# A change to a kernel

A Trainium2 kernel in raw Bass. Each change is traced through the code before it is run; then its result is given, and at the end why.

## The inputs

From the reference program:

~~~python
kernel_name = 'mk_decoder_postln_d2_seqx_r4_9381e5'
~~~

The reference program's inputs, by name, type and shape:

~~~text
x: float32 [2, 512, 512]
ctx_2048: float32 [2, 1024, 512]
mask_BxS2_ff1: float32 [2, 1024]
L0_attn_Wqkv: float32 [512, 1536]
L0_attn_bqkv: float32 [1536]
L0_attn_Wout: float32 [512, 512]
L0_attn_bout: float32 [512]
L0_attn_slopes: float32 [16]
L0_xattn_Wq: float32 [512, 512]
L0_xattn_bq: float32 [512]
L0_xattn_Wkv: float32 [512, 1024]
L0_xattn_bkv: float32 [1024]
L0_xattn_Wp: float32 [512, 512]
L0_xattn_bp: float32 [512]
L0_ffn_router_w: float32 [8, 512]
L0_ffn_gate_w: float32 [8, 1024, 512]
L0_ffn_up_w: float32 [8, 1024, 512]
L0_ffn_down_w: float32 [8, 512, 1024]
L1_attn_Wq: float32 [2048, 512]
L1_attn_Wk: float32 [2048, 512]
L1_attn_Wv: float32 [2048, 512]
L1_attn_Wo: float32 [512, 2048]
L1_attn_gq: float32 [128]
L1_attn_gk: float32 [128]
L1_xattn_Wq: float32 [512, 512]
L1_xattn_bq: float32 [512]
L1_xattn_Wk: float32 [512, 512]
L1_xattn_bk: float32 [512]
L1_xattn_Wv: float32 [512, 512]
L1_xattn_bv: float32 [512]
L1_xattn_Wqf: float32 [64, 32]
L1_xattn_Wkf: float32 [64, 32]
L1_xattn_Wo: float32 [512, 512]
L1_xattn_bo: float32 [512]
L1_ffn_w_gate: int8 [512, 2048]
L1_ffn_w_up: int8 [512, 2048]
L1_ffn_w_down: int8 [2048, 512]
L1_ffn_s_gate: float32 [2048]
L1_ffn_s_up: float32 [2048]
L1_ffn_s_down: float32 [512]
~~~

## The kernel

This version passes the check below. Parts that the changes do not touch are left out, as marked.

~~~python
import math
from contextlib import ExitStack
import concourse.bass as bass
from concourse import mybir
F32 = mybir.dt.float32
BF16 = mybir.dt.bfloat16
F16 = mybir.dt.float16
I16 = mybir.dt.int16
I8 = mybir.dt.int8
U32 = mybir.dt.uint32
U16 = mybir.dt.uint16
ALU = mybir.AluOpType
ACT = mybir.ActivationFunctionType
AX = mybir.AxisListType
RED = bass.bass_isa.ReduceOp
STAGES = (0, 1, 2, 3, 4, 5)
P = 128
B, S, D = 2, 512, 512
T = B * S
S2 = 1024
T2 = B * S2
DT = D // P
TT = T // P
CT = T2 // P
H = 16
HD = D // H
HG = P // HD
LN_EPS = 1e-5
KSLOTS = 2
MAGIC = 1.5 * 2.0 ** 23
ROW = D + 16
ROWS = ["l0a_bv", "l0a_bo", "l0x_bq", "l0x_bk", "l0x_bv", "l0x_bp", "l1x_bv", "l1x_bo", "l1f_sd"]
COLS = {"l0a_bq": (0, 4), "l0a_bk": (4, 4), "l1x_bq": (8, 4), "l1x_bk": (12, 4), "gq": (16, 1), "gk": (17, 1),
        "sg": (18, 16), "su": (34, 16), "mask": (50, 16)}
NCOL = 66
class Chain:
    def __init__(self, eng, sem, i=0, per=0, base=0):
        self.eng, self.sem, self.i, self.per, self.base, self.n = eng, sem, i, per, base, 0
# ... lines 39 to 46 left out
def hold(eng, sem, value, tick, by=1):
    eng.wait_ge(sem, value)
    eng.sem_inc(tick, by)
class Core:
    def __init__(self, nc, ctx, dram, out):
        self.nc, self.ctx, self.dram, self.out = nc, ctx, dram, out
        sb = lambda name, shape, dt=F32: ctx.enter_context(nc.sbuf_tensor(name, shape, dt))
        self.X = sb("X", [P, TT, D])
        self.XT = sb("XT", [P, DT, T])
        self.rows = sb("rows", [P, len(ROWS), D])
        self.slopes = sb("slopes", [P, H])
        self.cols = sb("cols", [P, NCOL])
        self.ident = sb("ident", [P, P])
        self.ident16 = sb("ident16", [P, P], BF16)
        self.ones = sb("ones", [P, P])
        self.eps = sb("eps", [P, 3])
# ... lines 63 to 65 left out
    def row(self, name):
        return self.rows[:, ROWS.index(name), :]
    def col(self, name, n=0):
        return self.cols[:, COLS[name][0] + n:COLS[name][0] + n + 1]
class Ternary:
    E, M, N = 8, 3, 4096
    Q = E * M
    RING = 3
    CH, CW = 4, 1024
    def __init__(self, nc, ctx, dram):
        self.nc = nc
        sb = lambda name, shape, dt=F32: ctx.enter_context(nc.sbuf_tensor(f"tw_{name}", shape, dt))
        sem = lambda n: nc.alloc_semaphore(f"tw_{n}")
        self.asum = sb("asum", [P, self.Q, self.CH])
        self.mean = sb("mean", [P, self.Q])
        self.scale = sb("scale", [P, self.Q])
        self.parts = nc.dram_tensor("ternary", (self.E, self.M, P, self.N), BF16, kind="Internal").ap()
        self.srcs = [dram[n].rearrange("e (k p) n -> e p k n", p=P) for n in ("l0f_g", "l0f_u", "l0f_d")]
        self.summed, self.mean_ok, self.chain, self.scaled, self.raised, self.signed, self.stored = (
            sem(n) for n in ("summed", "mean_ok", "chain", "scaled", "raised", "signed", "stored"))
        self.w_in = [sem(f"w_in{s}") for s in range(self.RING)]
        self.cleared = sem("cleared")
    def room(self, Z, junk):
        self.W = Z[:, 0:self.RING * self.N].rearrange("p (s n) -> p s n", s=self.RING)
        self.Wt = Z[:, self.RING * self.N:].bitcast(BF16)
        self.junk = junk
    def load(self, sp, q):
        if q >= self.Q:
            return
        if q >= self.RING:
            sp.wait_ge(self.signed, (q - self.RING + 1) * self.CH)
        src = self.srcs[q % self.M][q // self.M]
        dst = self.W[:, q % self.RING].rearrange("p (k n) -> p k n", k=src.shape[1])
        sp.dma_start(dst, src).then_inc(self.w_in[q % self.RING], 16)
# ... lines 100 to 111 left out
    def total(self, pe, ones, dst, q):
        if q >= self.Q:
            return
        pe.wait_ge(self.summed, (q + 1) * self.CH)
        if q >= 1:
            pe.wait_ge(self.chain, q * 2 - 1)
        self.nc.tensor.matmul(dst, ones, self.asum[:, q, :], start=True, stop=True).then_inc(self.mean_ok, 1)
    def raise_up(self, dve, src, q):
        if q >= self.Q:
            return
        V = self.nc.vector
        mean, scale = self.mean[:, q:q + 1], self.scale[:, q:q + 1]
# ... lines 124 to 133 left out
    def signs(self, act, bias, q, h):
# ... lines 135 to 138 left out
        self.nc.scalar.activation(self.Wt[:, part], self.W[:, q % self.RING, part], ACT.Sign,
                                  bias=bias).then_inc(self.signed, 1)
def stage(nc, name):
    st = ExitStack()
    sb = lambda n, shape, dt=F32: st.enter_context(nc.sbuf_tensor(f"{name}_{n}", shape, dt))
    ps = lambda n, shape, dt=F32: st.enter_context(nc.psum_tensor(f"{name}_{n}", shape, dt))
    sem = lambda n: nc.alloc_semaphore(f"{name}_{n}")
    return st, sb, ps, sem
def load_late(c, sp):
    sp.dma_start(c.rows[:], c.dram["rows"].rearrange("(o r) d -> o r d", o=1)
                 .to_broadcast([P, len(ROWS), D])).then_inc(c.rows_in, 16)
    sp.dma_start(c.X[:], c.dram["x"].rearrange("(t p) d -> p t d", p=P)).then_inc(c.late_in, 16)
def load_inputs(c):
    nc = c.nc
    st, sb, ps, sem = stage(nc, "ld")
    with st:
# ... lines 155 to 157 left out
        block = st.enter_context(nc.Block())
        @block.sync
        def _(sp):
            src = c.dram["xT"].rearrange("(k p) t -> p k t", p=P)
            sp.dma_start(c.XT[:, 0], src[:, 0]).then_inc(c.xt_in[0], 16)
        @block.gpsimd
        def _(pool):
            nc.gpsimd.memset(c.ones[:], 1.0).then_inc(filled, 1)
            nc.gpsimd.memset(c.eps[:, 0:1], LN_EPS).then_inc(filled, 1)
            nc.gpsimd.memset(c.eps[:, 1:2], MAGIC).then_inc(filled, 1)
            nc.gpsimd.memset(c.eps[:, 2:3], -MAGIC).then_inc(filled, 1)
            nc.gpsimd.memset(c.ident[:], 0.0).then_inc(filled, 1)
            pool.wait_ge(filled, 5)
            nc.gpsimd.affine_select(out=c.ident[:], in_=c.ident[:], compare_op=ALU.not_equal, fill=1.0, base=0,
# ... lines 172 to 178 stand in the diff
        xb = c.X if bias is None else sb("xb", [P, TT, D])
        tot = sb("tot", [P, TT, D]) if AT is not None or W is not None or chosen is not None else c.X
        stats = sb("stats", [P, TT, 6])
        mv = sb("mv", [P, TT, 2])
        std = sb("std", [P, TT])
        py = ps("y", [P, 4, D])
        pt = ps("t", [P, 2, DT, P])
# ... lines 186 to 191 stand in the diff
            weighted = sem("weighted")
        block = st.enter_context(nc.Block())
        if chosen is not None:
            @block.gpsimd
            def _(pool):
                for t in range(TT):
                    for k in range(2):
                        nc.gpsimd.indirect_dma_start(
                            out=got[:, k, t, :], out_offset=None, in_=c.slot_out,
                            in_offset=bass.IndirectOffsetOnAxis(ap=slot[:, k, t:t + 1], axis=0)).then_inc(gathered[t], 16)
        if bias is not None:
            @block.gpsimd
# ... lines 204 to 209 stand in the diff
                if t >= 4:
                    pe.wait_ge(summed, t - 3)
                for k in range(kt):
                    mm = nc.tensor.matmul(py[:, t % 4, :], AT[:, k, t * P:(t + 1) * P], W[:, k, :],
                                          start=(k == 0), stop=(k == kt - 1))
                mm.then_inc(y_done, 1)
# ... lines 216 to 222 stand in the diff
            for t in range(TT):
                if AT is not None:
                    product(t)
                if t >= 3 and not last:
                    turn(t - 3)
                if t % 2 and t // 2 < len(jobs):
                    tw.total(pe, c.ones[:], pM[:], jobs[t // 2] + 1)
            if not last:
                for t in range(TT - 3, TT):
                    turn(t)
        def finish(t, dve, link):
            dve.wait_ge(root, t + 1)
# ... lines 235 to 240 stand in the diff
            for t in range(TT):
                if bias is not None:
                    dve.wait_ge(biased, t + 1)
                if AT is not None:
                    dve.wait_ge(y_done, t + 1)
                if chosen is not None:
                    dve.wait_ge(gathered[t], 32)
                    nc.vector.scalar_tensor_tensor(tot[:, t, :], got[:, 0, t, :], w[:, t, 0:1], c.X[:, t, :],
                                                   ALU.mult, ALU.add).then_inc(weighted, 1)
                    dve.wait_ge(weighted, t + 1)
                    nc.vector.scalar_tensor_tensor(tot[:, t, :], got[:, 1, t, :], w[:, t, 1:2], tot[:, t, :],
                                                   ALU.mult, ALU.add).then_inc(summed, 1)
                    dve.wait_ge(summed, t + 1)
                elif tot is not c.X:
                    y = W[:, t, :] if AT is None else py[:, t % 4, :]
                    nc.vector.tensor_tensor(tot[:, t, :], y, xb[:, t, :], ALU.add).then_inc(summed, 1)
                    dve.wait_ge(summed, t + 1)
                link.did(nc.vector.bn_stats(stats[:, t, :], tot[:, t, :])).settle()
# ... lines 259 to 267 stand in the diff
        def _(act):
            def root_of(t):
                act.wait_ge(chain, aggregated(t))
# ... lines 271 to 277 stand in the diff
                if t >= lag and not last:
                    put(t - lag)
                if t < 2 * len(jobs):
                    for h in range(Ternary.CH):
                        if t % 2 == 0:
                            tw.signs(act, c.eps[:, 2:3], jobs[t // 2], h)
                        else:
                            tw.magnitudes(act, jobs[t // 2] + 2, h)
            if not last:
                if AT is None and chosen is None and tot is not c.X:
                    act.wait_ge(summed, TT)
# ... lines 289 to 292 left out
            def _(sp):
                for q in jobs:
                    tw.store(sp, q)
                    tw.load(sp, q + Ternary.RING)
        if last:
            @block.sync
            def _(sp):
                dst = c.out.rearrange("(t p) d -> p t d", p=P)
                for t in range(TT):
                    sp.wait_ge(normed, t + 1)
                    sp.dma_start(dst[:, t, :], c.X[:, t, :]).then_inc(stored, 16)
                sp.wait_ge(stored, 16 * TT)
def lightning_attention(c, last):
    nc, tw = c.nc, c.tw
    st, sb, ps, sem = stage(nc, "la")
    KT = S // P
    NS = B * DT
    with st:
        AT = sb("AT", [P, DT, T])
        Wo = sb("Wo", [P, DT, D])
        inner = ExitStack()
        isb = lambda n, shape, dt=F32: inner.enter_context(nc.sbuf_tensor(f"la_{n}", shape, dt))
        ips = lambda n, shape, dt=F32: inner.enter_context(nc.psum_tensor(f"la_{n}", shape, dt))
        with inner:
# ... lines 317 to 329 left out
            bank = ips("bank", [P, 8, D])
# ... lines 331 to 338 left out
            v_ok, v_out, q_ok, q_out, k_ok, k_out, qd_out, t_ok, kd_out, s_ok, p_out, u_ok, chain, state_out, o_ok, o_out = (
# ... lines 340 to 462 left out
            def _(act):
# ... lines 464 to 470 left out
                def take(s):
                    g, b = groups[s]
                    act.wait_ge(q_ok, s + 1)
                    nc.scalar.activation(qT[:, s % 2, :], bank[:, 0, :], ACT.Identity,
                                         bias=c.col("l0a_bq", g)).then_inc(q_out, 1)
# ... lines 476 to 550 left out
def quantise_rows(c, name, keys, W, w_in, bias, pre, heads_out, scale_out, jobs, kept=None):
    nc, tw = c.nc, c.tw
    st, sb, ps, sem = stage(nc, name)
    N = CT if keys else TT
# ... lines 555 to 557 left out
    V, vmax, vscale, VC, KS, QS, KSd, QSd, k_in, q_in = kept or [None] * 10
    with st:
# ... lines 560 to 562 left out
        hi, mid, lo = (sb(n, [P, 2, DT, 2, P], BF16) for n in ("hi", "mid", "lo"))
        rest = sb("rest", [P, 2, DT, P])
        vabs = c.XT[:, 0, :].rearrange("p (s d) -> p s d", s=2)
        pK, pV = ps("K", [P, 2, D]), ps("V", [P, 2, D])
        pT = ps("T", [P, 2, DT, P])
        pM = ps("m", [P, Ternary.CH])
        k_ok, k_out, v_ok, v_out, vabs_ok, vmaxed, chain, coded, turned, got_hi, t_out, split, lo_ok = (
            sem(n) for n in ("k_ok", "k_out", "v_ok", "v_out", "vabs_ok", "vmaxed", "chain", "coded", "turned",
                             "got_hi", "t_out", "split", "lo_ok"))
# ... lines 572 to 575 left out
        if keys:
            VQ = CT // 4
# ... lines 578 to 581 left out
        block = st.enter_context(nc.Block())
# ... lines 583 to 592 left out
            def load(n, s):
                sp.dma_start(xin[:, s], src[:, :, bass.ds(n * P, P)]).then_inc(x_in[s], 16)
# ... lines 595 to 624 left out
            def _(pool):
                def step(n, s):
                    if live(n - 2):
                        m, s, g, q = n - 2, (s - 2) % BODY, (s - 2) % BODY // 2, s % 2
                        hold(pool, t_out, m + 3, pool_ticks)
                        nc.gpsimd.tensor_tensor(rest[:, q], rest[:, q], hi[:, g, :, q], ALU.subtract).then_inc(split, 1)
                        hold(pool, split, m * 2 + 1, pool_ticks)
                        nc.gpsimd.tensor_copy(mid[:, g, :, q], rest[:, q]).then_inc(split, 1)
                        hold(pool, split, m * 2 + 2, pool_ticks)
                        nc.gpsimd.tensor_tensor(lo[:, g, :, q], rest[:, q], mid[:, g, :, q],
                                                ALU.subtract).then_inc(lo_ok, 1)
                steps(pool, step)
# ... lines 637 to 781 left out
    st, sb, ps, sem = stage(nc, "cx")
# ... lines 783 to 788 left out
        core = ExitStack()
        csb = lambda n, shape, dt=F32: core.enter_context(nc.sbuf_tensor(f"cx_{n}", shape, dt))
# ... lines 791 to 802 left out
                V, vmax = psb("V", [P, CT, D]), psb("vmax", [P, D])
# ... lines 804 to 809 left out
                    def _(sp):
                        sp.dma_start(Wq[:], c.dram["l0x_wq"].rearrange("(k p) n -> p k n", p=P)).then_inc(wq_in, 16)
                        sp.dma_start(Wkv[:], c.dram["l0x_wkv"].rearrange("(k p) n -> p k n", p=P)).then_inc(wkv_in, 16)
                    @block.vector
                    def _(dve):
                        nc.vector.memset(vmax[:], 0.0).then_inc(zeroed, 1)
# ... lines 816 to 821 left out
        AT, Wp, zero = sb("AT", [P, DT, T]), sb("Wp", [P, DT, D]), sb("zero", [P, ROW], BF16)
# ... lines 823 to 831 left out
                fsem(n) for n in ("chain", "scaled", "done", "turned", "out", "w_in"))
            block = fin.enter_context(nc.Block())
            @block.gpsimd
            def _(pool):
                nc.gpsimd.memset(zero[:], 0.0).then_inc(blank, 1)
            @block.sync
            def _(sp):
                sp.dma_start(Wp[:], c.dram["l0x_wp"].rearrange("(k p) n -> p k n", p=P)).then_inc(w_in, 16)
                sp.wait_ge(blank, 1)
                sp.dma_start(c.slot_rows.rearrange("(j p) r -> p j r", p=P),
                             zero[:].bitcast(U16).rearrange("p (o r) -> p o r", o=1)
                             .to_broadcast([P, 2 * TT + Ternary.E - 1, ROW])).then_inc(c.tw.cleared, 16)
                sp.wait_ge(w_in, 16)
# ... lines 845 to 861 left out
    def _(pe):
        for t in range(TT):
            if ready is not None:
                pe.wait_ge(ready, t + 1)
            if t >= 2:
                pe.wait_ge(out_ok, t - 1)
            for f in range(DT):
                mm = nc.tensor.transpose(pt[:, t % 2, f, :], y[:, t, f * P:(f + 1) * P], c.ident[:])
            mm.then_inc(turned, 1)
    @block.scalar
    def _(act):
        for t in range(TT):
            act.wait_ge(turned, t + 1)
            nc.scalar.copy(yT[:, :, t * P:(t + 1) * P], pt[:, t % 2]).then_inc(out_ok, 1)
# ... lines 876 to 881 left out
    st, sb, ps, sem = stage(nc, "sm")
# ... lines 883 to 890 left out
        bias = sb("bias", [P, NU])
# ... lines 892 to 899 left out
        block = st.enter_context(nc.Block())
# ... lines 901 to 1004 left out
    st, sb, ps, sem = stage(nc, "fx")
    E = Ternary.E
    NT = 2 * TT + E - 1
# ... lines 1008 to 1017 left out
        w_in, scattered = sem("w_in"), sem("scattered")
        pre = ExitStack()
# ... lines 1020 to 1043 left out
            def _(sp):
                sp.dma_start(R[:], c.dram["l0f_r"].rearrange("(k p) e -> p k e", p=P)).then_inc(r_in, 16)
                for e in range(SLOTS):
                    if e >= 1:
                        sp.wait_ge(w_in, 16 * e)
                    load_expert(sp, tw, TW, w_in, e, SLOTS)
# ... lines 1050 to 1084 left out
            def _(act):
                act.wait_ge(centred, 1)
                nc.scalar.activation(pb[:], lg[:], ACT.Exp).then_inc(powered, 1)
# ... lines 1088 to 1181 left out
    st, sb, ps, sem = stage(nc, "ex")
    E, I = Ternary.E, 2 * D
    IT = I // P
# ... lines 1185 to 1203 left out
        gu_ok, relued, squared, a_ok, chain, scaled, lifted, coded, y_ok, y_out = (
            sem(n) for n in ("gu_ok", "relued", "squared", "a_ok", "chain", "scaled", "lifted", "coded", "y_ok",
                             "y_out"))
        block = st.enter_context(nc.Block())
# ... lines 1208 to 1210 left out
            def load(n):
                if n < NT:
                    if n >= RX:
                        sp.wait_ge(gu_ok, 2 * (n - RX) + 2)
                    rows = slice(n * P, (n + 1) * P)
                    sp.dma_start(XC[:, n % RX], c.slot_rows[rows, 0:D].bitcast(BF16), transpose=True).then_inc(x_in[n % RX], 16)
                    sp.dma_start(inv3[:, n, :], c.slot_rows.bitcast(F32)[rows, D // 2:D // 2 + 2]).then_inc(x_in[n % RX], 16)
# ... lines 1218 to 1255 left out
            def down(n):
                pe.wait_ge(turned[n % 2], n // 2 * 16 + 16)
                if n >= 2:
                    pe.wait_ge(y_out, n - 1)
                for k in range(IT):
                    part = bass.ds(at[n] * (Ternary.M * Ternary.N) + (2 * Ternary.N + k * D), D)
                    mm = nc.tensor.matmul(pY[:, n % 2, :], ACT_[:, n % 2, k, :], flat[:, part],
                                          start=(k == 0), stop=(k == IT - 1))
                mm.then_inc(y_ok, 1)
# ... lines 1265 to 1362 left out
def causal_attention(c, last):
    nc = c.nc
    st, sb, ps, sem = stage(nc, "ca")
# ... lines 1366 to 1369 left out
    scale = float(HW) ** -0.5
# ... lines 1371 to 1397 left out
    with st:
        core = ExitStack()
        csb = lambda n, shape, dt=F32: core.enter_context(nc.sbuf_tensor(f"ca_{n}", shape, dt))
        cps = lambda n, shape, dt=F32: core.enter_context(nc.psum_tensor(f"ca_{n}", shape, dt))
        with core:
# ... lines 1403 to 1406 left out
            QT = c.XT[:].rearrange("p k t -> p (k t)").bitcast(BF16).rearrange("p (b x t) -> p b x t", b=B, t=S)
            V = csb("V", [P, 2, TT, D], BF16)
# ... lines 1409 to 1412 left out
            PT = csb("PT", [P, 2, 8 * QT_, P], BF16)
            A = csb("A", [P, 2, 2, HPG, S], BF16)
            ss, rt, rq = csb("ss", [P, 2, 16]), csb("rt", [P, 2, 16]), csb("rq", [P, B, 16])
# ... lines 1416 to 1418 left out
            bank = cps("bank", [P, 8, D])
# ... lines 1420 to 1425 left out
            (masked, gain, gain_row, gain_ok, xhigh, xsplit, whigh, wfirst, wchain, wsplit, proj,
             v_hi, dve_off, q_hi, squared, reduced, root, inv, rq_ok, k_hi, staged, s_ok,
             dchain, biased, e_ok, inv_s, p_hi, lo_ok, o_ok, o_hi, o_out, y_ok, y_out) = (
                core.enter_context(nc.semaphore(f"ca_{n}")) for n in names)
            ring = lambda n, k: [core.enter_context(nc.semaphore(f"ca_{n}{s}")) for s in range(k)]
# ... lines 1431 to 1442 left out
                def load(x):
                    kind, g = WSEQ[x]
                    for f in range(2):
                        n, k = x * 2 + f, f * (DT // 2)
                        src = (osrc[:, g * HPG + k:g * HPG + k + DT // 2, :] if kind == 3
                               else srcs[kind][:, k:k + DT // 2, g * D:(g + 1) * D])
                        if 2 <= n < 4:
                            sp.wait_ge(wfirst, n - 1)
                        elif n >= 4:
                            sp.wait_ge(wsplit, n - 3)
                        sp.dma_start(Wf[:, f], src).then_inc(w_in[f], 16)
# ... lines 1454 to 1646 left out
            def _(dve):
                W = nc.vector
# ... lines 1649 to 1661 left out
                wide = G[:].rearrange("p (o d) -> p o d", o=1).to_broadcast([P, HPG, HW])
# ... lines 1663 to 1711 left out
                def low(u):
# ... lines 1713 to 1750 left out
def split_parts(c, name, items, blocks):
    nc = c.nc
    st, sb, ps, sem = stage(nc, name)
    every = items + [blocks]
    with st:
        x_in = [sem(f"in{n}") for n in range(len(every))]
        high, low, cleared = sem("high"), sem("low"), sem("cleared")
        block = st.enter_context(nc.Block())
        @block.gpsimd
        def _(pool):
            nc.gpsimd.memset(blocks[0], 0.0).then_inc(cleared, 1)
            x, h, l, src = items[0]
            pool.wait_ge(high, 1)
            nc.gpsimd.tensor_tensor(l, x, h, ALU.subtract).then_inc(cleared, 1)
        @block.sync
        def _(sp):
            for n, (x, h, l, src) in enumerate(items):
                if src is not None:
                    sp.dma_start(x, src).then_inc(x_in[n], 16)
            sp.wait_ge(cleared, 1)
            for x, src in blocks[3]:
                sp.dma_start(x, src).then_inc(x_in[-1], 16)
        @block.scalar
        def _(act):
            for n, (x, h, l, src) in enumerate(every):
                if src is not None:
                    act.wait_ge(x_in[n], 16 * len(src) if n == len(items) else 16)
                nc.scalar.copy(h, x).then_inc(high, 1)
        @block.vector
        def _(dve):
            for n, (x, h, l, src) in enumerate(every):
                if n == 0:
                    continue
                dve.wait_ge(high, n + 1)
                nc.vector.tensor_tensor(l, x, h, ALU.subtract).then_inc(low, 1)
def part_product(nc, dst, xs, ws, kt):
    parts = [(p, q, k) for k in range(kt) for p, q in ((0, 0), (0, 1), (1, 0))]
    for x, (p, q, k) in enumerate(parts):
        mm = nc.tensor.matmul(dst, xs(p, k), ws(q, k), start=(x == 0), stop=(x == len(parts) - 1))
    return mm
def linear_cross_attention(c, last):
    nc = c.nc
    st, sb, ps, sem = stage(nc, "lx")
    FD = 64
    HP = H // 2
    VW = 2 * HD + 2
    with st:
        y = c.XT[:].rearrange("p k t -> p (k t)").rearrange("p (t d) -> p t d", d=D)
        core = ExitStack()
        csb = lambda n, shape, dt=F32: core.enter_context(nc.sbuf_tensor(f"lx_{n}", shape, dt))
        with core:
# ... lines 1802 to 1804 left out
            V = csb("V", [P, CT * HP * VW])
# ... lines 1806 to 1809 left out
            with proj:
                psb = lambda n, shape, dt=F32: proj.enter_context(nc.sbuf_tensor(f"lx_{n}", shape, dt))
                C = psb("C", [P, 2, DT, T2], BF16)
                X = psb("X", [P, 2, DT, T], BF16)
                W = psb("W", [P, 3, 2, DT, D], BF16)
                Wf = K[:, 0:3 * DT * D].rearrange("p (m k n) -> p m k n", m=3, k=DT)
                Cf = V[:, 0:DT * T2].rearrange("p (k t) -> p k t", k=DT)
                csrc = c.dram["ctxT"].rearrange("(k p) t -> p k t", p=P)
                split_parts(c, "lxs",
                            [(c.XT[:], X[:, 0], X[:, 1], None)]
                            + [(Wf[:, m], W[:, m, 0], W[:, m, 1], c.dram[n].rearrange("(k p) n -> p k n", p=P))
                               for m, n in enumerate(("l1x_wq", "l1x_wk", "l1x_wv"))]
                            + [(Cf[:, k], C[:, 0, k], C[:, 1, k], csrc[:, k]) for k in range(DT)],
                            (BDf, BD[:, 0], BD[:, 1],
                             [(BDf[j * HD:(j + 1) * HD, m, j * FD:(j + 1) * FD], c.dram[n])
# ... lines 1825 to 1830 stand in the diff
        with fin:
            fsem = lambda n: fin.enter_context(nc.semaphore(f"lf_{n}"))
            pt = fin.enter_context(nc.psum_tensor("lf_t", [P, 2, DT, P], F32))
            ready, turned, out_ok, w_in = fsem("ready"), fsem("turned"), fsem("out"), fsem("w_in")
            block = fin.enter_context(nc.Block())
# ... lines 1836 to 1844 stand in the diff
    NK, NQ = T2 // 512, T // 512
    NS = NK + NQ
    VT = CT // DT
    with st:
        bank = ps("bank", [P, 8, D])
        made, high, low, v_ok, v_out, ones_ok = (sem(n) for n in ("made", "high", "low", "v_ok", "v_out", "ones"))
        block = st.enter_context(nc.Block())
        flat = lambda ap: ap.rearrange("p a n -> p (a n)")
        def dst(part, x, g):
            buf, n = (KP[:, part], x) if x < NK else (Q[:, part], x - NK)
            return flat(buf[:, bass.ds(g, 1), n * 512:(n + 1) * 512])
        bias = lambda x, g: c.cols[:, bass.ds(g + COLS["l1x_bk" if x < NK else "l1x_bq"][0], 1)]
        @block.gpsimd
        def _(pool):
            nc.gpsimd.memset(Vt[:, :, :, 2 * HD:2 * HD + 2], 1.0).then_inc(ones_ok, 1)
        @block.tensor
        def _(pe):
            with pe.Fori(0, DT) as g:
                for x in range(NS):
                    pe.wait_ge(low, g * NS + (x + 1))
                    src, m, n = (C, 1, x) if x < NK else (X, 0, x - NK)
                    part_product(nc, bank[:, x, :], lambda p, k: W[:, m, p, k, bass.ds(g * P, P)],
                                 lambda q, k: src[:, q, k, n * 512:(n + 1) * 512], DT).then_inc(made, 1)
                for s in range(VT):
                    pe.wait_ge(v_out, g * VT + (s + 1))
                    part_product(nc, bank[:, NS + s % 2, :], lambda p, k: C[:, p, k, bass.ds(g * (VT * P) + s * P, P)],
                                 lambda q, k: W[:, 2, q, k, :], DT).then_inc(v_ok, 1)
        @block.scalar
        def _(act):
            with act.Fori(0, DT) as g:
                for x in range(NS):
                    act.wait_ge(made, g * NS + (x + 1))
                    nc.scalar.activation(dst(0, x, g), bank[:, x, :], ACT.Identity, bias=bias(x, g)).then_inc(high, 1)
# ... lines 1878 to 1892 left out
def linear_core(c, KP, Q, Vt, BD, y, FD, HP, VW):
    nc = c.nc
    st, sb, ps, sem = stage(nc, "lc")
    BT = S2 // P
    QB = S // P
    with st:
# ... lines 1899 to 1902 left out
        bank = ps("bank", [P, 8, D])
        f_ok, f_out, kv_ok, kv_out, zeroed, q_ok, q_out, n_ok, n_out, dchain = (
            sem(n) for n in ("f_ok", "f_out", "kv_ok", "kv_out", "zeroed", "q_ok", "q_out", "n_ok", "n_out", "dchain"))
        block = st.enter_context(nc.Block())
        flat = lambda ap: ap.rearrange("p a n -> p (a n)")
        wide = lambda b: bank[:, b, 0:4 * VW].rearrange("p (h c) -> p h c", h=4)
        @block.gpsimd
        def _(pool):
            nc.gpsimd.memset(kv[:], 0.0).then_inc(zeroed, 1)
# ... lines 1912 to 1946 left out
        def _(act):
# ... lines 1948 to 1950 left out
            with act.Fori(0, B) as b:
# ... lines 1952 to 1958 left out
                for h in range(HP):
                    act.wait_ge(q_ok, b * HP + (h + 1))
                    nc.scalar.activation(qf[:, h, :], bank[:, 6 + h % 2, :], ACT.Relu).then_inc(q_out, 1)
        @block.vector
        def _(dve):
            dve.sem_inc(f_out, 2)
            dve.sem_inc(n_out, 2)
            with dve.Fori(0, B) as b:
# ... lines 1967 to 1973 left out
                for t in range(QB):
                    dve.wait_ge(n_ok, b * QB + (t + 1 + QB))
                    for n in range(2):
                        q = b * (QB * 4) + (t * 4 + n * 2)
                        num = wide(2 * (t % 2) + n)
                        d = den[:, t % 2, 4 * n:4 * n + 4, :]
                        nc.vector.tensor_scalar(d, num[:, :, 2 * HD:2 * HD + 2], 1e-8, None, ALU.add).then_inc(dchain, 1)
                        dve.wait_ge(dchain, q + 1)
                        nc.vector.reciprocal(d, d).then_inc(dchain, 1)
                        dve.wait_ge(dchain, q + 2)
                        for j in range(2):
                            ins = nc.vector.tensor_tensor(
                                y[:, bass.ds(b * QB + t, 1), n * 256:(n + 1) * 256]
# ... lines 1987 to 2127 stand in the diff
        c.tw = Ternary(nc, ctx, dram)
        early = ExitStack()
        c.Z = early.enter_context(nc.sbuf_tensor("room", [P, Ternary.RING * Ternary.N + Ternary.N // 2], F32))
        junk = early.enter_context(nc.sbuf_tensor("tw_junk", [P, Ternary.CW], BF16))
        c.tw.room(c.Z, junk[:])
        before = nc.snapshot_sems()
        load_inputs(c)
        for n in STAGES:
            if n in (1, 3) and n != STAGES[0]:
                nc.clear_and_free_semaphores(nc.allocated_since(before))
                nc.all_engine_barrier()
            SUBLAYERS[n](c, n == STAGES[-1])
# ... lines 2140 to 2143 left out
def kernel(**inputs):
# ... lines 2145 to 2159 left out
        "cols": np.concatenate([tiles(a["L0_attn_bqkv"][:2 * D]), tiles(a["L1_xattn_bq"]), tiles(a["L1_xattn_bk"]),
                                tiles(a["L1_attn_gq"]), tiles(a["L1_attn_gk"]), tiles(a["L1_ffn_s_gate"]),
                                tiles(a["L1_ffn_s_up"]), tiles(a["mask_BxS2_ff1"])], axis=1),
# ... lines 2163 to 2173 left out
    feeds, dram = {}, {}
    for name, arr in arrays.items():
        feeds[f"in_{name}"] = np.ascontiguousarray(arr)
        dram[name] = nc.dram_tensor(f"in_{name}", arr.shape, mybir.dt.from_np(arr.dtype), kind="ExternalInput").ap()
# ... lines 2178 to 2181 left out
~~~

## The check

Each version is built for the chip and then run in the instruction-level simulator with its race detector on. The run must end, and the outputs must be finite and agree with the reference within bounds. A version can fail by a data race, a semaphore race, a deadlock, NaN or inf, wrong values, a read of memory that it has not written, or a refusal by the build. The simulator fills memory that was never written with NaN and refuses most reads of bytes that still belong to an earlier tile. The race detector takes semaphore waits and drains, with what follows from them, as order. Queue order serves between TensorE's matmuls and transposes, except in the row-tile case below; on another engine it does not order a compute instruction's write after an earlier compute instruction's read, whatever the distance. It also counts as data races, when nothing orders them, two engines on one PSUM bank and 32-partition quadrant, reads included; two matmuls from different row tiles of one tiling mode into one bank and quadrant; and two Pool instructions in which different Q7 cores both read or both write the same 16 partitions, the cores being counted from each operand's start partition. A wait on an engine's compute instruction covers its earlier compute instructions. Most reads of SBUF or PSUM bytes last written under another tensor's name are refused, padding included.

## Change 1, to the kernel above

~~~diff
--- before.py
+++ after.py
@@ -172,7 +172,7 @@
                                     pattern=[[-1, P]], channel_multiplier=1).then_inc(shaped, 1)
             pool.wait_ge(shaped, 1)
             nc.gpsimd.tensor_copy(c.ident16[:], c.ident[:]).then_inc(shaped, 1)
-def project_and_norm(c, name, AT, kt, W, bias, last=False, jobs=(), chosen=None):
+def project_and_norm(c, name, AT, kt, W, bias, last=False, jobs=(), chosen=None, ffw=None):
     nc, tw = c.nc, c.tw
     st, sb, ps, sem = stage(nc, name)
     with st:
@@ -186,6 +186,7 @@
         pM = ps("m", [P, Ternary.CH]) if jobs else None
         biased, y_done, summed, chain, root, normed, turned, xt_done, stored = (
             sem(n) for n in ("biased", "y_done", "summed", "chain", "root", "normed", "turned", "xt_done", "stored"))
+        halved = sem("halved") if ffw is not None else None
         if chosen is not None:
             got, slot, w = chosen
             gathered = [sem(f"gathered{t}") for t in range(TT)]
@@ -204,6 +205,10 @@
             def _(pool):
                 for t in range(TT):
                     nc.gpsimd.tensor_tensor(xb[:, t, :], c.X[:, t, :], bias, ALU.add).then_inc(biased, 1)
+                if ffw is not None:
+                    for m in range(2):
+                        pool.wait_ge(ffw.w_in[m], 16)
+                        nc.gpsimd.tensor_copy(ffw.W[:, m], ffw.Wi[:, m].bitcast(I8)).then_inc(ffw.cast, 1)
         @block.tensor
         def _(pe):
             def product(t):
@@ -216,7 +221,7 @@
             def turn(t):
                 pe.wait_ge(normed, t + 1)
                 if t >= 2:
-                    pe.wait_ge(xt_done, t - 1)
+                    pe.wait_ge(xt_done if ffw is None else halved, t - 1)
                 for f in range(DT):
                     mm = nc.tensor.transpose(pt[:, t % 2, f, :], c.X[:, t, f * P:(f + 1) * P], c.ident[:])
                 mm.then_inc(turned, 1)
@@ -235,6 +240,11 @@
             link.did(nc.vector.reciprocal(std[:, t:t + 1], std[:, t:t + 1])).settle()
             nc.vector.tensor_scalar(c.X[:, t, :], tot[:, t, :], mv[:, t, 0:1], std[:, t:t + 1],
                                     ALU.subtract, ALU.mult).then_inc(normed, 1)
+        def remainder(t, dve):
+            at = slice(t * P, (t + 1) * P)
+            dve.wait_ge(xt_done, t + 1)
+            nc.vector.tensor_tensor(ffw.X2[:, 1, :, at], pt[:, t % 2], ffw.X2[:, 0, :, at],
+                                    ALU.subtract).then_inc(halved, 1)
         @block.vector
         def _(dve):
             link = Chain(dve, chain)
@@ -259,9 +269,14 @@
                 link.did(nc.vector.bn_aggr(mv[:, t, :], stats[:, t, :]))
                 if t >= 1:
                     finish(t - 1, dve, link)
+                if ffw is not None and t >= 4:
+                    remainder(t - 4, dve)
                 if t % 2 and t // 2 < len(jobs):
                     tw.raise_up(dve, pM[:], jobs[t // 2] + 1)
             finish(TT - 1, dve, link)
+            if ffw is not None:
+                for t in range(TT - 4, TT):
+                    remainder(t, dve)
         def aggregated(t):
             return 2 * (t + 1) + max(t - 1, 0)
         @block.scalar
@@ -271,7 +286,8 @@
                 nc.scalar.activation(std[:, t:t + 1], mv[:, t, 1:2], ACT.Sqrt, bias=c.eps[:, 0:1]).then_inc(root, 1)
             def put(t):
                 act.wait_ge(turned, t + 1)
-                nc.scalar.copy(c.XT[:, :, t * P:(t + 1) * P], pt[:, t % 2]).then_inc(xt_done, 1)
+                dst = c.XT if ffw is None else ffw.X2[:, 0]
+                nc.scalar.copy(dst[:, :, t * P:(t + 1) * P], pt[:, t % 2]).then_inc(xt_done, 1)
             lag = 2 if AT is not None or chosen is not None else TT
             for t in range(TT):
                 root_of(t)
@@ -1825,6 +1841,7 @@
                               for m, n in enumerate(("l1x_wqf", "l1x_wkf")) for j in range(HG)]))
                 project_linear(c, C, X, W, KP, Q, Vt)
             linear_core(c, KP, Q, Vt, BD, y, FD, HP, VW)
+        ffw = c.ffw = FfnWeights(nc)
         AT = sb("AT", [P, DT, T])
         Wo = sb("Wo", [P, DT, D])
         fin = ExitStack()
@@ -1836,9 +1853,10 @@
             @block.sync
             def _(sp):
                 sp.dma_start(Wo[:], c.dram["l1x_wo"].rearrange("(k p) n -> p k n", p=P)).then_inc(w_in, 16)
+                ffw.load(sp, c.dram)
                 sp.wait_ge(w_in, 16)
             to_feature_major(nc, block, c, y, AT, pt, None, turned, out_ok)
-        project_and_norm(c, "lxo", AT, DT, Wo, c.row("l1x_bo"), last)
+        project_and_norm(c, "lxo", AT, DT, Wo, c.row("l1x_bo"), last, ffw=ffw)
 def project_linear(c, C, X, W, KP, Q, Vt):
     nc = c.nc
     st, sb, ps, sem = stage(nc, "lp")
@@ -1987,141 +2005,178 @@
                                 .rearrange("p a (h j c) -> p (a h) j c", j=2, c=HD)[:, :, j, :],
                                 num[:, :, j * HD:(j + 1) * HD], d[:, :, j:j + 1].to_broadcast([P, 4, HD]), ALU.mult)
                     ins.then_inc(n_out, 1)
+class FfnWeights:
+    I = 2048
+    def __init__(self, nc):
+        self.st = ExitStack()
+        sb = lambda n, shape, dt: self.st.enter_context(nc.sbuf_tensor(f"fw_{n}", shape, dt))
+        self.Wi = sb("Wi", [P, 3, DT * self.I // 4], mybir.dt.int32)
+        self.W = sb("W", [P, 3, DT * self.I], F16)
+        self.X2 = sb("X2", [P, 2, DT, T], F16)
+        self.w_in = [nc.alloc_semaphore(f"fw_in{m}") for m in range(3)]
+        self.cast = nc.alloc_semaphore("fw_cast")
+    def load(self, sp, dram):
+        for m, n in enumerate(("l1f_g", "l1f_u", "l1f_d")):
+            sp.dma_start(self.Wi[:, m, :].rearrange("p (k n) -> p k n", n=dram[n].shape[1]),
+                         dram[n].rearrange("(k p) n -> p k n", p=P)).then_inc(self.w_in[m], 16)
 def int8_ffn(c, last):
-    nc = c.nc
+    nc, ffw = c.nc, c.ffw
     st, sb, ps, sem = stage(nc, "ff")
-    I = 2048
+    I = FfnWeights.I
     IT = I // P
-    NT = T // 512
+    N = 512
+    NT = T // N
+    QB = N // P
+    NI = NT * IT
+    BOUND = 2.0 ** 17
+    X2 = ffw.X2
+    W = [ffw.W[:, m] for m in range(3)]
     with st:
-        X3 = sb("X3", [P, 3, DT, T], BF16)
-        Wg, Wu, Wd = (sb(n, [P, DT * I], BF16) for n in ("Wg", "Wu", "Wd"))
-        F3 = sb("F3", [P, 3, IT, 512], BF16)
+        F2 = sb("F2", [P, 2, IT, N], F16)
+        sg, gt, fu = (sb(n, [P, 2, N]) for n in ("sg", "gt", "fu"))
+        ss, su = sb("ss", [P, IT]), sb("su", [P, IT])
+        top, peak, wide, unit = sb("top", [P, 1]), sb("peak", [1, 1]), sb("wide", [P, 1]), sb("unit", [P, 1])
+        stats, mv, std = sb("stats", [P, TT, 6]), sb("mv", [P, TT, 2]), sb("std", [P, TT])
         acc = c.XT[:].rearrange("p k t -> p (k t)").rearrange("p (t d) -> p t d", d=D)
-        pre = ExitStack()
-        with pre:
-            psb = lambda n, shape, dt=F32: pre.enter_context(nc.sbuf_tensor(f"fp_{n}", shape, dt))
-            psem = lambda n: pre.enter_context(nc.semaphore(f"fp_{n}"))
-            Wi = psb("Wi", [P, 3, DT * I // 4], mybir.dt.int32)
-            w_in = [psem(f"w_in{m}") for m in range(3)]
-            cast, xh, xr, xm = psem("cast"), psem("xh"), psem("xr"), psem("xm")
-            block = pre.enter_context(nc.Block())
-            @block.sync
-            def _(sp):
-                for m, n in enumerate(("l1f_g", "l1f_u", "l1f_d")):
-                    sp.dma_start(Wi[:, m, :].rearrange("p (k n) -> p k n", n=c.dram[n].shape[1]),
-                                 c.dram[n].rearrange("(k p) n -> p k n", p=P)).then_inc(w_in[m], 16)
-            @block.scalar
-            def _(act):
-                nc.scalar.copy(X3[:, 0], c.XT[:]).then_inc(xh, 1)
-                act.wait_ge(xr, 1)
-                nc.scalar.copy(X3[:, 1], c.XT[:]).then_inc(xm, 1)
-                act.wait_ge(w_in[1], 16)
-                nc.scalar.copy(Wu[:], Wi[:, 1, :].bitcast(I8)).then_inc(cast, 1)
-            @block.vector
-            def _(dve):
-                dve.wait_ge(xh, 1)
-                nc.vector.tensor_tensor(c.XT[:], c.XT[:], X3[:, 0], ALU.subtract).then_inc(xr, 1)
-                dve.wait_ge(w_in[0], 16)
-                nc.vector.tensor_copy(Wg[:], Wi[:, 0, :].bitcast(I8)).then_inc(cast, 1)
-                dve.wait_ge(xm, 1)
-                nc.vector.tensor_tensor(X3[:, 2], c.XT[:], X3[:, 1], ALU.subtract).then_inc(cast, 1)
-                dve.wait_ge(w_in[2], 16)
-                nc.vector.tensor_copy(Wd[:], Wi[:, 2, :].bitcast(I8)).then_inc(cast, 1)
-        core = ExitStack()
-        with core:
-            csb = lambda n, shape, dt=F32: core.enter_context(nc.sbuf_tensor(f"fc_{n}", shape, dt))
-            csem = lambda n: core.enter_context(nc.semaphore(f"fc_{n}"))
-            gt, sg, fu, r1 = (csb(n, [P, 2, 512]) for n in ("gt", "sg", "fu", "r1"))
-            bank = core.enter_context(nc.psum_tensor("fc_bank", [P, 8, D], F32))
-            made, silu, g_out, fused, hi, rest, mid, low, y_ok, y_out = (
-                csem(n) for n in ("made", "silu", "g_out", "fused", "hi", "rest", "mid", "low", "y_ok", "y_out"))
-            block = core.enter_context(nc.Block())
-            QB = 512 // P
-            @block.tensor
-            def _(pe):
-                with pe.Fori(0, NT) as h:
-                    for i in range(IT):
-                        n = h * IT + i
-                        s = i % 2
-                        pe.wait_ge(fused, n + 1)
-                        for m, w in ((0, Wg), (1, Wu)):
-                            for k in range(DT):
-                                for p in range(3):
-                                    mm = nc.tensor.matmul(bank[:, 2 * s + m, :], w[:, k * I + i * P:k * I + (i + 1) * P],
-                                                          X3[:, p, k, bass.ds(h * 512, 512)],
-                                                          start=(k == 0 and p == 0), stop=(k == DT - 1 and p == 2))
-                        mm.then_inc(made, 1)
-                    pe.wait_ge(low, h * IT + IT)
-                    for t in range(QB):
-                        pe.wait_ge(y_out, h * QB + (t + 1))
-                        for i in range(IT):
-                            for p in range(3):
-                                mm = nc.tensor.matmul(bank[:, 4 + t % 4, :], F3[:, p, i, t * P:(t + 1) * P],
-                                                      Wd[:, i * D:(i + 1) * D], start=(i == 0 and p == 0),
-                                                      stop=(i == IT - 1 and p == 2))
-                        mm.then_inc(y_ok, 1)
-            def parts(h, i, act):
-                n = h * IT + i
-                act.wait_ge(fused, n + 3)
-                act.wait_ge(y_ok, h * QB + 1)
-                nc.scalar.copy(F3[:, 0, i, :], fu[:, i % 2, :]).then_inc(hi, 1)
-                act.wait_ge(rest, n + 1)
-                nc.scalar.copy(F3[:, 1, i, :], r1[:, i % 2, :]).then_inc(mid, 1)
-            @block.scalar
-            def _(act):
-                act.sem_inc(silu, 2)
-                with act.Fori(0, NT) as h:
-                    for i in range(IT):
-                        n = h * IT + i
-                        s = i % 2
-                        act.wait_ge(made, n + 1)
-                        act.wait_ge(fused, n + 1)
-                        nc.scalar.activation(sg[:, s, :], bank[:, 2 * s, :], ACT.Sigmoid,
-                                             scale=c.col("sg", i)).then_inc(silu, 1)
-                        if i >= 1:
-                            parts(h, i - 1, act)
-                    parts(h, IT - 1, act)
-            @block.gpsimd
-            def _(pool):
-                with pool.Fori(0, NT) as h:
-                    for i in range(IT):
-                        n = h * IT + i
-                        pool.wait_ge(mid, n + 1)
-                        nc.gpsimd.tensor_tensor(F3[:, 2, i, :], r1[:, i % 2, :], F3[:, 1, i, :],
-                                                ALU.subtract).then_inc(low, 1)
-            @block.vector
-            def _(dve):
-                V = nc.vector
-                dve.sem_inc(fused, 2)
-                dve.sem_inc(y_out, 4)
-                dve.sem_inc(y_ok, 1)
-                with dve.Fori(0, NT) as h:
-                    def fuse(i):
-                        n, s = h * IT + i, i % 2
-                        dve.wait_ge(silu, n + 3)
-                        V.scalar_tensor_tensor(gt[:, s, :], bank[:, 2 * s, :], c.col("sg", i), sg[:, s, :],
-                                               ALU.mult, ALU.mult).then_inc(g_out, 1)
-                        dve.wait_ge(g_out, n + 1)
-                        V.scalar_tensor_tensor(fu[:, s, :], bank[:, 2 * s + 1, :], c.col("su", i), gt[:, s, :],
-                                               ALU.mult, ALU.mult).then_inc(fused, 1)
-                    def remainder(i):
-                        n, s = h * IT + i, i % 2
-                        dve.wait_ge(hi, n + 1)
-                        if i >= 2:
-                            dve.wait_ge(low, n - 1)
-                        V.tensor_tensor(r1[:, s, :], fu[:, s, :], F3[:, 0, i, :], ALU.subtract).then_inc(rest, 1)
-                    for i in range(IT):
-                        fuse(i)
-                        if i >= 1:
-                            remainder(i - 1)
-                    remainder(IT - 1)
-                    for t in range(QB):
-                        n = h * QB + t
-                        dve.wait_ge(y_ok, n + 2)
-                        V.tensor_tensor(acc[:, bass.ds(h * QB + t, 1), :].rearrange("p a n -> p (a n)"),
-                                        bank[:, 4 + t % 4, :], c.row("l1f_sd"), ALU.mult).then_inc(y_out, 1)
-        project_and_norm(c, "ffo", None, 0, acc, None, last)
+        bank = ps("bank", [P, 8, N])
+        scales, topped, spread, made, silu, gated, fused, high, low, y_ok, y_out, summed, chain, root, normed, stored = (
+            sem(n) for n in ("scales", "topped", "spread", "made", "silu", "gated", "fused", "high", "low", "y_ok",
+                             "y_out", "summed", "chain", "root", "normed", "stored"))
+        block = st.enter_context(nc.Block())
+        @block.gpsimd
+        def _(pool):
+            pool.wait_ge(ffw.w_in[2], 16)
+            nc.gpsimd.tensor_copy(W[2], ffw.Wi[:, 2].bitcast(I8)).then_inc(ffw.cast, 1)
+        @block.tensor
+        def _(pe):
+            def gate_up(n):
+                h, i, s = n // IT, n % IT, n % 2
+                if n >= 2:
+                    pe.wait_ge(fused, n - 1)
+                for m in range(2):
+                    for k in range(DT):
+                        for p in range(2):
+                            mm = nc.tensor.matmul(bank[:, 2 * s + m, :], W[m][:, k * I + i * P:k * I + (i + 1) * P],
+                                                  X2[:, p, k, h * N:(h + 1) * N],
+                                                  start=(k == 0 and p == 0), stop=(k == DT - 1 and p == 1))
+                mm.then_inc(made, 1)
+            def down(y):
+                h, t = y // QB, y % QB
+                if y >= 3:
+                    pe.wait_ge(y_out, y - 2)
+                for i in range(IT):
+                    if t == 0:
+                        pe.wait_ge(low, h * IT + i + 1)
+                    for p in range(2):
+                        mm = nc.tensor.matmul(bank[:, 4 + y % 3, :], F2[:, p, i, t * P:(t + 1) * P],
+                                              W[2][:, i * D:(i + 1) * D], start=(i == 0 and p == 0),
+                                              stop=(i == IT - 1 and p == 1))
+                mm.then_inc(y_ok, 1)
+            pe.wait_ge(scales, 2)
+            nc.tensor.transpose(bank[0:1, 7, 0:P], top[:], c.ident[:]).then_inc(topped, 1)
+            for h in range(NT):
+                for i in range(IT):
+                    gate_up(h * IT + i)
+                    if h == 0 and i == 0:
+                        pe.wait_ge(scales, 3)
+                        nc.tensor.matmul(bank[:, 7, P:P + 1], c.ones[0:1, :], peak[:], start=True,
+                                         stop=True).then_inc(spread, 1)
+                if h == 0:
+                    pe.wait_ge(ffw.cast, 3)
+                for t in range(QB):
+                    down(h * QB + t)
+        @block.scalar
+        def _(act):
+            def sigmoid(n):
+                s = n % 2
+                act.wait_ge(made, n + 1)
+                if n >= 2:
+                    act.wait_ge(gated, n - 1)
+                nc.scalar.activation(sg[:, s, :], bank[:, 2 * s, :], ACT.Sigmoid,
+                                     scale=c.col("sg", n % IT)).then_inc(silu, 1)
+            def upper(n):
+                act.wait_ge(fused, n + 1)
+                if n >= IT:
+                    act.wait_ge(y_ok, n // IT * QB)
+                nc.scalar.copy(F2[:, 0, n % IT, :], fu[:, n % 2, :]).then_inc(high, 1)
+            for n in range(NI):
+                sigmoid(n)
+                if n >= 1:
+                    upper(n - 1)
+            upper(NI - 1)
+            for lo, hi, at in ((0, TT - 1, 3 * TT - 3), (TT - 1, TT, 3 * TT)):
+                act.wait_ge(chain, at)
+                nc.scalar.activation(std[:, lo:hi], mv[:, lo:hi, 1], ACT.Sqrt, bias=c.eps[:, 0:1]).then_inc(root, 1)
+        @block.vector
+        def _(dve):
+            V = nc.vector
+            def fuse(n):
+                i, s = n % IT, n % 2
+                dve.wait_ge(silu, n + 1)
+                if n >= 2:
+                    dve.wait_ge(fused, n - 1)
+                V.scalar_tensor_tensor(gt[:, s, :], bank[:, 2 * s, :], c.col("sg", i), sg[:, s, :],
+                                       ALU.mult, ALU.mult).then_inc(gated, 1)
+                if n == 0:
+                    dve.wait_ge(spread, 1)
+                    V.tensor_scalar(wide[:], bank[:, 7, P:P + 1], 1e-30, BOUND, ALU.max, ALU.mult).then_inc(scales, 1)
+                    dve.wait_ge(scales, 4)
+                    V.reciprocal(unit[:], wide[:]).then_inc(scales, 1)
+                    dve.wait_ge(scales, 5)
+                    su_in = c.cols[:, COLS["su"][0]:COLS["su"][0] + IT]
+                    V.tensor_scalar(su[:], su_in, unit[:], None, ALU.mult).then_inc(scales, 1)
+                    dve.wait_ge(scales, 6)
+                dve.wait_ge(gated, n + 1)
+                if n >= 2:
+                    dve.wait_ge(low, n - 1)
+                V.scalar_tensor_tensor(fu[:, s, :], bank[:, 2 * s + 1, :], su[:, i:i + 1], gt[:, s, :],
+                                       ALU.mult, ALU.mult).then_inc(fused, 1)
+            def lower(n):
+                dve.wait_ge(high, n + 1)
+                V.tensor_tensor(F2[:, 1, n % IT, :], fu[:, n % 2, :], F2[:, 0, n % IT, :], ALU.subtract).then_inc(low, 1)
+            def total(y):
+                dve.wait_ge(y_ok, y + 1)
+                V.scalar_tensor_tensor(acc[:, y, :], bank[:, 4 + y % 3, :], wide[:], c.row("l1f_sd"),
+                                       ALU.mult, ALU.mult).then_inc(y_out, 1)
+                dve.wait_ge(y_out, y + 1)
+                V.tensor_tensor(acc[:, y, :], acc[:, y, :], c.X[:, y, :], ALU.add).then_inc(chain, 1)
+                dve.wait_ge(chain, 3 * y + 1)
+                V.bn_stats(stats[:, y, :], acc[:, y, :]).then_inc(chain, 1)
+                dve.wait_ge(chain, 3 * y + 2)
+                V.bn_aggr(mv[:, y, :], stats[:, y, :]).then_inc(chain, 1)
+            def normed_tiles(lo, hi, group):
+                dve.wait_ge(root, group + 1)
+                V.reciprocal(std[:, lo:hi], std[:, lo:hi]).then_inc(summed, 1)
+                dve.wait_ge(summed, group + 1)
+                for y in range(lo, hi):
+                    V.tensor_scalar(c.X[:, y, :], acc[:, y, :], mv[:, y, 0:1], std[:, y:y + 1],
+                                    ALU.subtract, ALU.mult).then_inc(normed, 1)
+            V.tensor_tensor(ss[:], c.cols[:, COLS["sg"][0]:COLS["sg"][0] + IT],
+                            c.cols[:, COLS["su"][0]:COLS["su"][0] + IT], ALU.mult).then_inc(scales, 1)
+            dve.wait_ge(scales, 1)
+            V.tensor_reduce(top[:], ss[:], AX.X, ALU.max, apply_absolute_value=True).then_inc(scales, 1)
+            dve.wait_ge(topped, 1)
+            V.tensor_reduce(peak[:], bank[0:1, 7, 0:P], AX.X, ALU.max).then_inc(scales, 1)
+            for h in range(NT):
+                for i in range(IT):
+                    n = h * IT + i
+                    fuse(n)
+                    if i >= 1:
+                        lower(n - 1)
+                lower(h * IT + IT - 1)
+                for t in range(QB if h < NT - 1 else QB - 1):
+                    total(h * QB + t)
+            normed_tiles(0, TT - 1, 0)
+            total(TT - 1)
+            normed_tiles(TT - 1, TT, 1)
+        @block.sync
+        def _(sp):
+            dst = c.out.rearrange("(t p) d -> p t d", p=P)
+            for t in range(TT):
+                sp.wait_ge(normed, t + 1)
+                sp.dma_start(dst[:, t, :], c.X[:, t, :]).then_inc(stored, 16)
+            sp.wait_ge(stored, 16 * TT)
+    ffw.st.close()
 def build_program(nc, dram, out):
     with ExitStack() as ctx:
         c = Core(nc, ctx, dram, out)
~~~

### Trace

1. Hunks in order.
   - `project_and_norm` gains `ffw=None` and a semaphore `halved`. Pool casts `ffw.W[:, 0..1]` from int8, raising `ffw.cast`.
   - PE `turn` waits on `halved` in place of `xt_done`. DVE gains `remainder`, writing `X2[:, 1]` from PSUM `pt`. ACT `put` writes `X2[:, 0]` in place of `c.XT`.
   - `linear_cross_attention` creates `FfnWeights` (Wi, W, X2, four semaphores), starts its loads and passes `ffw`.
   - `int8_ffn` is rewritten as one block without dynamic loops: F2, sg/gt/fu, `bank` of 8 banks, sixteen semaphores. Normalisation and the output store are inlined, and the call to `project_and_norm` goes.

2. Constants: T = 1024, N = 512, NT = 2, IT = 16, QB = 4, NI = 32, TT = 8, DT = 4.

3. Space. FfnWeights per partition: Wi 3·2048·4 = 24 KiB, W 3·8192·2 = 48 KiB, X2 2·4·1024·2 = 16 KiB, so 88 KiB. In `int8_ffn` F2 adds 32 KiB and sg/gt/fu 12 KiB. The printed Core tensors (X 16, XT 16, rows 18 KiB, small ones) take about 52 KiB, giving about 184 KiB. The removed code held 120 KiB plus the 24 KiB Wi on the same base. In `lxo` the sum is 52 + 88 + AT 16 + Wo 8 + xb 16 + tot 16 = about 196 KiB, under the 208 KiB that the Trainium skill gives in its SBUF page. The 56 KiB "room" must be gone by then; its closing line is left out, but the removed `int8_ffn` (52 + 144 KiB) could not have fitted beside it.

4. `project_and_norm` with `ffw`. `turn(t)` waits `halved` ≥ t-1, which is `remainder(t-2)`, the last reader of slot t%2. `remainder(t)` waits `xt_done` ≥ t+1, so ACT has finished reading that bank and writing X2's high part. Can this stall? At DVE trip t = 6, `remainder(2)` needs `put(2)`, on ACT at trip 4. `put(2)` needs `turn(2)`, on PE at trip 5, which needs normed 3 (DVE trip 3) and halved 1, `remainder(0)` at DVE trip 4. All precede trip 6. `product(5)` needs summed 2. At the tail, `remainder(4)` needs `put(4)`, which needs `turn(4)` and halved 3, issued at DVE trip 6. It closes.

5. Loads and casts. `w_in[m]` reaches 16 from one DMA each. Pool casts m = 0 and 1 after its wait, and m = 2 in the next block; PE waits `ffw.cast` ≥ 3 before the first `down`. `gate_up` reads W[0] and W[1], cast in the earlier block. The three increments come from one engine, so the count is not ambiguous.

6. The scale preamble. DVE raises `scales` to 1 (ss) and 2 (top). PE waits 2 and transposes [P,1] into `bank[0:1, 7, 0:P]`. DVE waits `topped` and raises 3 with `peak`. PE waits 3 after `gate_up(0)` and spreads through ones[0:1], K = 1, into bank 7 column 128. DVE waits `spread` before reading it. Bank 7 passes between PE and DVE under waits, and the two PE writes are separated by `scales` 3. Does `fuse(0)` wait on a later PE item? `spread` follows `gate_up(0)` directly, with only `scales` 3 needed, already issued by DVE. Closed.

7. Slots inside the main loop. `gate_up(n)` waits `fused` ≥ n-1, so `fuse(n-2)` has read both banks, and `silu` orders ACT's read before that. `sg` is protected by `gated` ≥ n-1, `gt` by `fused` ≥ n-1, `fu` by `low` ≥ n-1, with `high` implied. F2's second half is protected by `y_ok` ≥ 4. Buffer reuse is ordered.

8. Engine order at the half boundary, by hand.
   - PE, h = 0: `gate_up(0)` to `gate_up(15)`, then `down(0)` to `down(3)`, and only then `gate_up(16)`.
   - `down(0)` has t == 0 and runs `pe.wait_ge(low, h * IT + i + 1)` up to `low` ≥ 16.
   - DVE raises `low` to 16 with `lower(h * IT + IT - 1)` = `lower(15)`, which runs `dve.wait_ge(high, n + 1)`, `high` ≥ 16.
   - ACT raises `high` to 16 with `upper(15)`.

   Where does `upper(15)` stand on ACT? The loop is `for n in range(NI): sigmoid(n)` then `if n >= 1: upper(n - 1)`. It runs straight through 32 tiles with no break at 16, so `upper(15)` comes in trip 16, after `sigmoid(16)`.

9. `sigmoid(16)` opens with `act.wait_ge(made, n + 1)`, `made` ≥ 17. The seventeenth increment of `made` comes only from `gate_up(16)`, which stands on PE after `down(3)`. Values at the stop: `made` = 16, ACT waits for 17; `high` = 15 (upper 0 to 14), DVE waits for 16; `low` = 15, PE waits for 16 inside `down(0)` at i = 15. No other instruction increments these three semaphores, and no seed such as `sem_inc` is present. The suspicion does not close: PE waits for DVE, DVE for ACT, ACT for PE.

10. Is there an escape by queue behaviour? A wait holds the instructions behind it on ACT, and the Trainium skill calls the ScalarE queue strict FIFO. PE's partial reordering concerns weight loads only, with matmuls kept in program order, so `gate_up(16)` cannot jump ahead of `down`. The removed version avoided the cycle by calling `parts(h, IT - 1, act)` inside each h trip; the new loop has that flush only once, as `upper(NI - 1)` after n = 31.

11. Remaining places. `total(y)` uses `chain` 3y+1 to 3y+3, and ACT waits 21 for seven tiles, then 24: consistent. `y_out` ≥ y-2 fits three banks 4 to 6. The output store waits `normed` t+1. Semaphores `fw_*` are allocated in stage 4 and no clear stands between it and stage 5. Values: g·u scaled by peak·2^17 fits fp16 comfortably. No earlier fault was seen.

12. Weighing: space, slots, banks and the earlier block hold. The cycle at n = 16 in the last stage is certain on every schedule, because it follows from program order alone, and nothing found before it fails. The forecast is a deadlock among PE, DVE and ACT at the change of halves.

Verdict before the run: it deadlocks (chance of passing: 2 in 100).

### Result

The version deadlocked.

~~~text
DeadlockException: Deadlock detected!
simulate(): machine quiescent with 52 timeline(s) still parked — deadlock:
  core 0 I-25472: parked on SemWait { wait: SyncWait { sync_type: semaphore, id: 235, ant_name: Some("ff_low"), wait_mode: sem_ge_imm, wait_value: Some(16), wait_reg: None }, receive_overhead_ns: 29 }
  core 0 I-25489:
~~~

## Trying a fix

Steps 8 and 9 found this fault: I-25472, parked on `ff_low` for 16, is PE's wait in `down(0)` at i = 15. The cut line of I-25489 names nothing. ACT must issue `upper(15)` before `sigmoid(16)`, so each half needs its own flush.

~~~diff
--- before.py
+++ after.py
@@ -2102,7 +2102,8 @@
             for n in range(NI):
                 sigmoid(n)
-                if n >= 1:
+                if n % IT:
                     upper(n - 1)
-            upper(NI - 1)
+                if n % IT == IT - 1:
+                    upper(n)
             for lo, hi, at in ((0, TT - 1, 3 * TT - 3), (TT - 1, TT, 3 * TT)):
                 act.wait_ge(chain, at)
~~~

`upper(15)` needs only `fused` 16, from `fuse(15)`, so `low` reaches 16 and `down(0)` to `down(3)` can precede `gate_up(16)`. Each `upper` still runs once in order, so `high` keeps its 32 counts. `upper(16)` finds `y_ok` 4 without a new cycle. No space or semaphore is added. The risk left is a race or an accuracy fault in the new final stage that the deadlock hid. Chance of passing: 87 in 100.

The patched version passed the check.

The run confirms that the patch cures the deadlock and that no race or wrong value was hidden behind it; it was not run on a chip. "ACT must issue `upper(15)` before `sigmoid(16)`" is too strong: by the counts, `gate_up(16)` before `down(0)` on PE would also open the cycle, a place not tried here. Given up is only ACT's lookahead over the halves, which the printed PE order never allowed.

## Why change 1 failed

The rule that decides the case is that a wait holds what stands behind it on its engine, so a ring of waits that follows from program order stops on every schedule. For ACT and PE it rests on the queue order that step 10 cites. Before the change, `parts(h, IT - 1, act)` in each trip kept the order. The skill's page on debugging hangs lists unsatisfiable semaphore waits as a cause, so by that page a chip would hang too.

The trace in hindsight. Steps 8 and 9 decided it, and both hold. Step 3 rested in part on left-out lines, as it says of the line that closes the 56 KiB room; step 11's "allocated in stage 4" also rests on the unprinted order of `SUBLAYERS`. The patched version runs the same space, preamble and `remainder` code, so those doubts are settled for this check.

To carry over. When a dynamic loop with a flush per trip is unrolled into one software-pipelined loop, write out each engine's order at the old trip boundary, and check that no engine's last item of one half stands behind a wait on a first item of the next half that another engine issues only after waiting, directly or through a third engine, for that last item.
